# A change to a kernel

A Trainium2 kernel in raw Bass. Each change is traced through the code before it is run; then its result is given, and at the end why.

## The inputs

From the reference program:

~~~python
kernel_name = 'mk_conv_preact_d2_conv_nchw512_r4_0d3fc5'
~~~

The reference program's inputs, by name, type and shape:

~~~text
x: float32 [16, 128, 16, 16]
L0_conv_g_norm: float32 [128]
L0_conv_q_w1: float32 [128, 128]
L0_conv_q_dw: float32 [128, 1, 3, 3]
L0_conv_k_w1: float32 [128, 128]
L0_conv_k_dw: float32 [128, 1, 3, 3]
L0_conv_v_w1: float32 [128, 128]
L0_conv_v_dw: float32 [128, 1, 3, 3]
L0_conv_out_w: float32 [128, 128]
L0_conv_g_out: float32 [128]
L1_conv_w_qkv: float32 [384, 128]
L1_conv_w_dw: float32 [384, 1, 5, 5]
L1_conv_w_pw: float32 [384, 8, 1, 1]
L1_conv_w_proj: float32 [128, 256]
L1_conv_bn_gamma: float32 [128]
L1_conv_bn_beta: float32 [128]
L1_conv_bn_mean: float32 [128]
L1_conv_bn_var: float32 [128]
~~~

## The kernel

This version passes the check below. Parts that the changes do not touch are left out, as marked.

~~~python
from contextlib import ExitStack
import concourse.bass as bass
from concourse import mybir
F32 = mybir.dt.float32
F32R = mybir.dt.float32r
I32 = mybir.dt.int32
ALU = mybir.AluOpType
ACT = mybir.ActivationFunctionType
AX = mybir.AxisListType
P = 128
C = 128
B, HH, WW = 16, 16, 16
NPOS = HH * WW
PAIRS = B // 2
PC = 2 * NPOS
XL, XH = 4, 4
CG = 8
NG = 3 * C // CG
GT = C // CG
HD0 = 16
HD1 = 8
NH1 = C // HD1
K0, K1 = 3, 5
PITCH0 = WW + K0 // 2
PITCH1 = WW + K1 // 2
PAD = 16
FRONT1 = 11
TSLOTS = 4
EPS = 1e-5
ATT_EPS = 1e-15
RSQRT_MAGIC = 1597463007.0
NEWTON = 3
def conv_blocks_kernel(nc, x, g_norm, q_w1, q_dw, k_w1, k_dw, v_w1, v_dw, out_w, g_out,
                       w_qkv, w_dw, w_pw, w_proj, bn_gamma, bn_beta, bn_mean, bn_var, out):
    ctx = ExitStack()
    with ctx:
        def sb(name, shape, dt=F32):
            return ctx.enter_context(nc.sbuf_tensor(name, shape, dt))
        def sem(name):
            return ctx.enter_context(nc.semaphore(name))
        xin = sb("xin", [P, B * NPOS])
        half0 = xin[:, :].rearrange("p (i n) -> p i n", i=PAIRS)
        xres = sb("xres", [P, PAIRS, PC])
        cin = sb("cin", [P, NG, B * HH])
        cpos = sb("cpos", [P, 3, PAIRS, XL, C])
        tband = sb("tband", [P, TSLOTS, K1 * C])
        taps1 = sb("taps1", [P, NG * K1 * PITCH1])
        ring_v = sb("ring_v", [P, 2, 2, XL, C + 1])
        ctxm = sb("ctxm", [P, 2, 2, C + NH1])
        zflat = cpos[0:CG].rearrange("p t i x c -> p (t i x c)")
        Z1, W0 = 4096, 8704
        zrow0 = zflat[:, 0:2 * PAD + NG * K0 * PITCH0]
        zrow1 = zflat[:, Z1:Z1 + 2 * PAD + NG * K1 * PITCH1]
        w0t = sb("w0t", [P, 3 * C])
        owt = sb("owt", [P, C])
        w1t = sb("w1t", [P, 3 * C])
        wpt = sb("wpt", [P, 2, C])
        pw = sb("pw", [P, NG, CG])
        ident = sb("ident", [P, P])
        mean4 = sb("mean4", [P, P])
        mask16 = sb("mask16", [P, P])
        mask8 = sb("mask8", [P, P])
        mask_c = sb("mask_c", [P, CG])
        mask_b = sb("mask_b", [P, 2])
        vecs = sb("vecs", [P, 6])
        bn_inv = sb("bn_inv", [P, 1])
        bn_bias = sb("bn_bias", [P, 1])
        gstats = sb("gstats", [P, B, 6])
        gmv = sb("gmv", [P, B, 2])
        gtmp = sb("gtmp", [P, 3, B])
        newt = sb("newt", [P, 3, B])
        gn_s = sb("gn_s", [P, B])
        gn_b = sb("gn_b", [P, B])
        lstats = sb("lstats", [P, XL, 6])
        lmv = sb("lmv", [P, 2, XL, 2])
        lnt = sb("lnt", [P, 4, XL])
        ln_s = sb("ln_s", [P, 2, XL])
        ln_b = sb("ln_b", [P, 2, XL])
        kneg = sb("kneg", [P, B])
        ksum = sb("ksum", [P, B])
        krec = sb("krec", [P, B])
        qmax = sb("qmax", [P, PAIRS * XL])
        qsum = sb("qsum", [P, PAIRS * XL])
        den = sb("den", [P, 2, 2, 2, NH1])
        cflat = cpos[:, :, :, :, :].rearrange("p t i x c -> p (t i x c)")
        wst = [cflat[:, W0 + n * C:W0 + (n + 1) * C] for n in range(9)]
        wproj = cflat[:, W0 + 7 * C:W0 + 9 * C]
        pwst = cflat[:, W0 + 9 * C:W0 + 9 * C + 3 * CG].rearrange("p (t c) -> p t c", t=3)
        pwrep = cflat[:, W0 + 10 * C:W0 + 13 * C].rearrange("p (t x c) -> p t x c", t=3, x=WW)
        dwst0 = cflat[0:CG, W0 + 13 * C:W0 + 13 * C + NG * K0 * K0]
        dwst1 = cflat[0:CG, W0 + 17 * C:W0 + 17 * C + NG * K1 * K1]
        with nc.sbuf_tensor("rings", [P, 5, 2, PC], F32) as rings:
            ring_a, ring_b, ring_c, ring_d, ring_e = (rings[:, n] for n in range(5))
        band_parts = sb("band_parts", [P, TSLOTS, 2, K1 * C], F32R)
        with nc.sbuf_tensor("taps0", [P, NG * K0 * PITCH0], F32) as taps0:
            pass
        cin_parts = sb("cin_parts", [P, TSLOTS, 2, B * HH], F32R)
        bank = [ctx.enter_context(nc.psum_tensor(f"bank{n}", [P, 512], F32)) for n in range(8)]
        gn_sums = bank[3][:, 2 * C:4 * C], bank[7]
        s_x = [sem(f"x_quarter{n}_loaded") for n in range(4)]
        s_w0 = sem("block0_weights_loaded")
        s_w = sem("other_weights_loaded")
        s_dw = sem("taps_loaded")
        s_zero = sem("tap_rows_zeroed")
        s_z0 = sem("tap_rows0_ready")
        s_z1 = sem("tap_rows1_ready")
        s_t0 = sem("taps0_shifted")
        s_t1 = sem("taps1_shifted")
        s_pool = sem("pool_chain")
        s_ident = sem("identity_ready")
        s_const = sem("block_masks_ready")
        s_mask = sem("small_masks_ready")
        s_bnw = sem("bn_folded")
        s_wt = sem("weights_transposed")
        s_wte = sem("weights_out_of_psum")
        s_chain = sem("dve_chain")
        s_gnv = sem("gn_operand_ready")
        s_gnp = sem("gn_product_done")
        s_gn = sem("gn_ready")
        s_xp = sem("residual_ready")
        s_xg = sem("a_xg_ready")
        s_xgt = sem("a_xg_transposed")
        s_nrm_t = sem("a_normed_transposed")
        s_xn = sem("a_xn_ready")
        s_lmv = sem("ln_moments_ready")
        s_ln = sem("ln_ready")
        s_nrm = sem("normed_ready")
        s_qkv = sem("qkv_unit_done")
        s_cin = sem("conv_in_unit_ready")
        s_tb = sem("band_ready")
        s_hi = sem("high_parts_ready")
        s_lo = sem("low_parts_ready")
        s_grp = sem("conv_groups_done")
        s_ce = sem("conv_banks_free")
        s_qs = sem("a_q_shifted")
        s_qe = sem("a_q_exp")
        s_qn = sem("a_q_normed")
        s_kq = sem("a_kq_transposed")
        s_kn = sem("a_k_max_ready")
        s_ke = sem("a_k_exp_ready")
        s_qc = sem("a_q_channel_major")
        s_kt = sem("a_k_back_transposed")
        s_kp = sem("a_k_pos_major")
        s_vm = sem("a_v_masked")
        s_cx = sem("a_ctx_done")
        s_cm = sem("a_ctx_masked")
        s_o = sem("a_attn_done")
        s_th = sem("a_tanh_ready")
        s_sl = sem("a_silu_ready")
        s_pr = sem("a_proj_done")
        s_zt = sem("a_z_transposed")
        s_x1 = sem("x1_ready")
        s_xg1 = sem("b_xg_ready")
        s_q1 = sem("b_q_ready")
# ... lines 155 to 169 left out
        def tile(t, xl):
            return t[:, xl * P:(xl + 1) * P]
        def image(t, b):
            return t.rearrange("p (n y b) -> p n y b", b=2, y=HH)[:, :, :, b]
        def image3(t, b):
            return t.rearrange("p (l h y b) -> p l h y b", l=XL, h=XH, b=2)[:, :, :, :, b]
        def natural(t):
            return t.rearrange("p (y h l) -> p l h y", h=XH, l=XL)
        def head_q(h):
            return cpos[:, 0, :, :, h * HD0:(h + 1) * HD0].rearrange("p i x d -> p (i x) d")
# ... lines 180 to 197 left out
        def _(pool):
            g = nc.gpsimd
            links = [0]
            def link(ins):
                links[0] += 1
                ins.then_inc(s_pool, 1)
                pool.wait_ge(s_pool, links[0])
# ... lines 205 to 208 left out
            def block_diagonal(m, w):
                mw = m[:, :].rearrange("p (n w) -> p n w", w=w)
                link(g.affine_select(out=mw, in_=mw, compare_op=ALU.is_ge, fill=0.0, base=0,
                                     pattern=[[-w, P // w], [0, w]], channel_multiplier=1))
                return g.affine_select(out=mw, in_=mw, compare_op=ALU.is_ge, fill=0.0, base=w - 1,
                                       pattern=[[w, P // w], [0, w]], channel_multiplier=-1)
# ... lines 215 to 221 left out
            def layernorm(n):
# ... lines 223 to 230 left out
                for k in range(NEWTON):
                    link(g.tensor_tensor(out=t, in0=y, in1=y, op=ALU.mult))
                    link(g.tensor_tensor(out=t, in0=t, in1=w, op=ALU.mult))
                    link(g.tensor_scalar(t, t, -0.5, 1.5, ALU.mult, ALU.add))
                    if k == NEWTON - 1 and n >= 2:
                        pool.wait_ge(s_nrm, n - 1)
                    link(g.tensor_tensor(out=y if k < NEWTON - 1 else scale, in0=t, in1=y, op=ALU.mult))
# ... lines 238 to 251 left out
            def mask_v(i, ready):
                for b in range(2):
                    last = g.tensor_scalar(ring_v[:, i % 2, b, :, 0:C], cpos[:, 2, i], mask_b[:, b:b + 1], 1.0,
                                           ALU.mult, ALU.mult)
                last.then_inc(ready, 1)
# ... lines 257 to 283 left out
        def _(act):
            a = nc.scalar
            for n, w in enumerate((q_w1, k_w1, v_w1, out_w)):
                act.dma_start(wst[n], w).then_inc(s_w0, 16)
            act.dma_start(vecs[:, 0:1], g_norm.rearrange("(c a) -> c a", a=1)).then_inc(s_w0, 16)
            for t, w in enumerate((q_dw, k_dw, v_dw)):
                n = GT * K0 * K0
                act.dma_start(dwst0[:, t * n:(t + 1) * n].rearrange("c (g k) -> c g k", g=GT),
# ... lines 292 to 297 left out
            act.dma_start(pwst, w_pw.rearrange("(t p) c h w -> p t (c h w)", t=3)).then_inc(s_w, 16)
            for n, vec in enumerate((g_out, bn_gamma, bn_beta, bn_mean, bn_var)):
                act.dma_start(vecs[:, n + 1:n + 2], vec.rearrange("(c a) -> c a", a=1)).then_inc(s_w, 16)
            act.wait_ge(s_ident, 1)
# ... lines 302 to 306 left out
            def normed(n, src, dst):
                act.wait_ge(s_ln, n + 1)
                for xl in range(XL):
                    last = a.activation(tile(dst, xl), tile(src, xl), ACT.Identity,
                                        scale=ln_s[:, n % 2, xl:xl + 1], bias=ln_b[:, n % 2, xl:xl + 1])
                last.then_inc(s_nrm, 1)
            def xg(i):
                if i >= 2:
                    act.wait_ge(s_xgt, i - 1)
                for b in range(2):
                    n = 2 * i + b
                    last = a.activation(image3(ring_a[:, i % 2, :], b), natural(xin[:, n * NPOS:(n + 1) * NPOS]),
                                        ACT.Identity, scale=gn_s[:, n:n + 1], bias=gn_b[:, n:n + 1])
                last.then_inc(s_xg, 1)
            def front_normed(i):
                if i >= 2:
                    act.wait_ge(s_nrm_t, i - 1)
                normed(i, bank[i % 2][:, :], ring_b[:, i % 2, :])
            def xn(i):
                act.wait_ge(s_nrm_t, i + 1)
                if i >= 2:
                    act.wait_ge(s_qkv, 3 * (i - 1))
                a.copy(ring_c[:, i % 2, :], bank[2 + i % 2][:, :]).then_inc(s_xn, 1)
            act.wait_ge(s_gn, 1)
            xg(0)
            for step in range(PAIRS + 2):
                if 0 <= step - 2 < PAIRS:
                    xn(step - 2)
                if step + 1 < PAIRS:
                    if step + 1 == PAIRS // 2:
                        act.wait_ge(s_gn, 2)
                    xg(step + 1)
                if 0 <= step - 1 < PAIRS:
                    front_normed(step - 1)
            act.wait_ge(s_wt, 2)
            a.copy(w1t[:, :], bank[4][:, 0:3 * C])
            a.copy(pw[:, :, :].rearrange("p g c -> p (g c)"), bank[2][:, 0:3 * C])
            a.copy(wpt[:, :, :].rearrange("p t c -> p (t c)"), bank[3][:, 0:2 * C]).then_inc(s_wte, 1)
            for h in range(C // HD0):
                for b in range(2):
                    last = a.copy(image3(xres[:, h, :], b), natural(xin[:, (2 * h + b) * NPOS:(2 * h + b + 1) * NPOS]))
                last.then_inc(s_xp, 1)
                act.wait_ge(s_qs, h + 1)
                a.activation(head_q(h), head_q(h), ACT.Exp).then_inc(s_qe, 1)
            def k_exp(i):
                act.wait_ge(s_kn, i + 1)
                if i >= 2:
                    act.wait_ge(s_kt, i - 1)
                for b in range(2):
                    n = 2 * i + b
                    last = a.activation(image(ring_a[:, i % 2, :], b), image(bank[0][:, :], b), ACT.Exp,
                                        bias=kneg[:, n:n + 1], accum_out=ksum[:, n:n + 1])
                last.then_inc(s_ke, 1)
            def q_out(i):
                if i >= 2:
                    act.wait_ge(s_o, i - 1)
                a.copy(ring_b[:, i % 2, :], bank[1][:, :]).then_inc(s_qc, 1)
            def k_out(i):
                act.wait_ge(s_kt, i + 1)
                if i >= 2:
                    act.wait_ge(s_cx, i - 1)
                a.copy(ring_c[:, i % 2, :], bank[2][:, :]).then_inc(s_kp, 1)
            def tanh(i):
                act.wait_ge(s_o, i + 1)
                if i >= 2:
                    act.wait_ge(s_pr, i - 1)
                a.activation(ring_d[:, i % 2, :], bank[4][:, :], ACT.Tanh, scale=0.5).then_inc(s_th, 1)
            def z_normed(i):
                if i >= 2:
                    act.wait_ge(s_zt, i - 1)
                normed(PAIRS + i, bank[5 + i % 2][:, :], ring_e[:, i % 2, :])
            def xg1(i):
                act.wait_ge(s_gn, 3 + i // (PAIRS // 2))
                act.wait_ge(s_kt, PAIRS) if i < 2 else act.wait_ge(s_qkv, 3 * PAIRS + 3 * (i - 1))
                for b in range(2):
                    n = 2 * i + b
                    last = a.activation(image(ring_a[:, i % 2, :], b), image(xres[:, i, :], b),
                                        ACT.Identity, scale=gn_s[:, n:n + 1], bias=gn_b[:, n:n + 1])
                last.then_inc(s_xg1, 1)
            def front1(i):
                act.wait_ge(s_cin, 3 * PAIRS + 3 * i + 1)
                act.wait_ge(s_o, PAIRS) if i < 2 else act.wait_ge(s_qt1, i - 1)
                a.activation(ring_b[:, i % 2, :], bank[0][:, :], ACT.Relu).then_inc(s_q1, 1)
                act.wait_ge(s_cin, 3 * PAIRS + 3 * i + 2)
                act.wait_ge(s_cx, PAIRS) if i < 2 else act.wait_ge(s_kv, i - 1)
                a.activation(ring_c[:, i % 2, :], bank[1][:, :], ACT.Relu).then_inc(s_k1, 1)
                act.wait_ge(s_cin, 3 * PAIRS + 3 * i + 3)
                for b in range(2):
                    last = a.activation(ring_v[:, i % 2, b, :, 0:C],
                                        bank[2][:, :].rearrange("p (x c) -> p x c", x=XL),
                                        ACT.Copy, scale=mask_b[:, b:b + 1])
                last.then_inc(s_v1, 1)
            def q_out1(n):
                act.wait_ge(s_qt1, n + 1)
                act.wait_ge(s_pr, PAIRS) if n < 2 else act.wait_ge(s_num, n - 1)
                a.activation(ring_d[:, n % 2, :].rearrange("p (b n y) -> p b n y", b=2, y=HH),
                             bank[3][:, :].rearrange("p (n y b) -> p b n y", b=2, y=HH),
                             ACT.Copy if n < PAIRS else ACT.Relu).then_inc(s_qc1, 1)
            def half_out(i):
                act.wait_ge(s_ot, i + 1)
                a.copy(half0[:, i, :], bank[7][:, :]).then_inc(s_half, 1)
            for step in range(FRONT1 + PAIRS + 4):
                if 0 <= step - 3 < PAIRS:
                    tanh(step - 3)
                if 0 <= step - 1 < PAIRS:
                    q_out(step - 1)
                if 0 <= step - 5 < PAIRS:
                    z_normed(step - 5)
                if 0 <= step - 1 < PAIRS:
                    k_out(step - 1)
                if step < PAIRS:
                    k_exp(step)
                n = step - FRONT1
                if 0 <= n - 4 < PAIRS:
                    half_out(n - 4)
                if 0 <= n - 1 < PAIRS:
                    q_out1(n - 1)
                if 0 <= n + 1 < PAIRS and n + 1 != PAIRS // 2:
                    xg1(n + 1)
                if 0 <= n < PAIRS:
                    front1(n)
                if n + 1 == PAIRS // 2:
                    xg1(n + 1)
            act.wait_ge(s_num, PAIRS)
            act.wait_ge(s_ot, PAIRS)
            for g in range(NG):
                if g >= TSLOTS:
                    act.wait_ge(s_grp, NG + g + 1)
                a.copy(cin_parts[:, g % TSLOTS, 0, :], cin[:, g, :])
                act.wait_ge(s_tb, NG + g + 1)
                a.copy(band_parts[:, g % TSLOTS, 0, :], tband[:, g % TSLOTS, :]).then_inc(s_hi, 1)
            def k_relu(i):
                act.wait_ge(s_kv, PAIRS + i - 1)
                a.activation(ring_c[:, i % 2, :], cpos[:, 1, i].rearrange("p x c -> p (x c)"),
                             ACT.Relu).then_inc(s_k1, 1)
            def half1_out(i):
                act.wait_ge(s_ot, PAIRS + i + 1)
                if i >= 2:
                    act.wait_ge(s_fin, i - 1)
                a.copy(ring_a[:, i % 2, :], bank[7][:, :]).then_inc(s_half, 1)
            def y_out(i):
                act.wait_ge(s_y, i + 1)
                if i >= 2:
                    act.wait_ge(s_out[i % 2], 16 * (i // 2))
                for b in range(2):
                    last = a.copy(natural(ring_b[:, i % 2, b * NPOS:(b + 1) * NPOS]), image3(xres[:, i, :], b))
                last.then_inc(s_yp, 1)
            act.wait_ge(s_ce, 2 + NG)
            for step in range(PAIRS + 4):
                if 0 <= step - 4 < PAIRS:
                    y_out(step - 4)
                if 0 <= step - 2 < PAIRS:
                    half1_out(step - 2)
                if step < PAIRS:
                    k_relu(step)
                    q_out1(PAIRS + step)
        @block.vector
        def _(dve):
            v = nc.vector
            links = [0]
            def link(ins, meanwhile=None):
                links[0] += 1
                n = links[0]
                ins.then_inc(s_chain, 1)
                if meanwhile:
                    meanwhile.pop(0)()
                dve.wait_ge(s_chain, n)
            def rsqrt(dst, var, n, work=None):
                w, y, t = newt[:, 0, 0:n], newt[:, 1, 0:n], newt[:, 2, 0:n]
                link(v.tensor_scalar(w, var, EPS, None, ALU.add), work)
                link(v.tensor_scalar(y.bitcast(I32), w.bitcast(I32), -0.5, RSQRT_MAGIC, ALU.mult, ALU.add), work)
                for k in range(NEWTON):
                    link(v.tensor_tensor(t, y, y, ALU.mult), work)
                    link(v.scalar_tensor_tensor(out=t, in0=t, scalar=-0.5, in1=w, op0=ALU.mult, op1=ALU.mult), work)
                    link(v.scalar_tensor_tensor(out=y if k < NEWTON - 1 else dst, in0=t, scalar=1.5, in1=y,
                                                op0=ALU.add, op1=ALU.mult), work)
            def tap_rows():
                dve.wait_ge(s_dw, 16 * 4)
                for n, (zrow, st, ks, pitch, ready) in enumerate(((zrow0, dwst0, K0, PITCH0, s_z0),
                                                                  (zrow1, dwst1, K1, PITCH1, s_z1))):
                    dve.wait_ge(s_zero, n + 1)
                    rows = zrow[:, PAD:PAD + NG * ks * pitch].rearrange("c (r n) -> c r n", n=pitch)
                    v.tensor_copy(rows[:, :, 0:ks],
                                  st.rearrange("c (r k) -> c r k", k=ks)[:, :, ::-1]).then_inc(ready, 1)
            def small_masks():
                v.tensor_reduce(mask_c[:, :], ident[:, :].rearrange("p (j o) -> p o j", o=CG), op=ALU.add, axis=AX.X)
                link(v.tensor_reduce(mask_b[:, :], ident[:, :].rearrange("p (h y b) -> p b h y", h=XH, b=2),
                                     op=ALU.add, axis=AX.XY))
                for s in range(2):
                    for xl in range(XL):
                        last = v.tensor_copy(ring_v[:, s, :, xl, C], mask_b[:, :])
                last.then_inc(s_mask, 1)
            def fold_batchnorm():
                dve.wait_ge(s_w, 16 * 8)
                for t in range(3):
                    v.tensor_copy(pwrep[:, t], pwst[:, t, :].unsqueeze(1).broadcast_to([P, WW, CG]))
                rsqrt(bn_inv[:, :], vecs[:, 5:6], 1)
                link(v.tensor_tensor(bn_bias[:, :], bn_inv[:, :], vecs[:, 2:3], ALU.mult))
                v.tensor_scalar(wproj, wproj, bn_bias[:, :], None, ALU.mult).then_inc(s_bnw, 1)
                link(v.tensor_tensor(bn_inv[:, :], bn_bias[:, :], vecs[:, 4:5], ALU.mult))
                v.tensor_tensor(bn_bias[:, :], vecs[:, 3:4], bn_inv[:, :], ALU.subtract)
            def gn_aggregate(c, b0, n):
                for b in range(b0, b0 + n):
                    last = v.bn_aggr(gmv[:, b, :], gstats[:, b, :])
                last.then_inc(s_gnv, 1)
            def gn_variance(c, b0, n, ps):
                m, d = gtmp[:, 0, 0:n], gtmp[:, 1, 0:n]
                dve.wait_ge(s_gnp, 2 * c + 1)
                dve.wait_ge(s_gnv, 2 * c + 1)
                link(v.tensor_copy(m, ps[:, 0:n]))
                link(v.tensor_tensor(d, gmv[:, b0:b0 + n, 0], m, ALU.subtract))
                link(v.tensor_tensor(d, d, d, ALU.mult))
                v.tensor_tensor(gmv[:, b0:b0 + n, 1], gmv[:, b0:b0 + n, 1], d, ALU.add).then_inc(s_gnv, 1)
            def gn_scale(c, b0, n, ps):
                dve.wait_ge(s_gnp, 2 * c + 2)
                link(v.tensor_copy(gtmp[:, 2, 0:n], ps[:, B:B + n]))
                rsqrt(gn_s[:, b0:b0 + n], gtmp[:, 2, 0:n], n)
                v.scalar_tensor_tensor(out=gn_b[:, b0:b0 + n], in0=gtmp[:, 0, 0:n], scalar=-1.0,
                                       in1=gn_s[:, b0:b0 + n], op0=ALU.mult, op1=ALU.mult).then_inc(s_gn, 1)
            def moments(n, src, work):
                if n >= 1:
                    dve.wait_ge(s_lmv, n)
                for xl in range(XL):
                    last = v.bn_stats(lstats[:, xl, :], tile(src, xl))
                link(last, work)
                if n >= 2:
                    dve.wait_ge(s_ln, n - 1)
                for xl in range(XL):
                    last = v.bn_aggr(lmv[:, n % 2, xl, :], lstats[:, xl, :])
                last.then_inc(s_lmv, 1)
            def conv_in(t, i, ps):
                v.transpose(cin[:, t * GT:(t + 1) * GT, 32 * i:32 * i + 32],
                            ps[:, :].rearrange("p (x g c) -> p g x c", x=XL, c=CG)).then_inc(s_cin, 1)
            def x_stats(b0, b1):
                for b in range(b0, b1):
                    if b % 4 == 0:
                        dve.wait_ge(s_x[b // 4], 16)
                    last = v.bn_stats(gstats[:, b, :], xin[:, b * NPOS:(b + 1) * NPOS])
                return last
            link(x_stats(0, B // 2))
            gn_aggregate(0, 0, B // 2)
            gn_variance(0, 0, B // 2, bank[7])
            gn_scale(0, 0, B // 2, bank[7])
            x_stats(B // 2, 3 * B // 4)
            for step in range(PAIRS + 3):
                work = []
                if 0 <= step - 3 < PAIRS:
                    def unit(t, i=step - 3):
                        u = 3 * i + t
                        dve.wait_ge(s_qkv, u + 1)
                        conv_in(t, i, bank[4 + u % 4])
# ... lines 558 to 563 left out
                if step == 0:
                    link(x_stats(3 * B // 4, B))
                    gn_aggregate(1, B // 2, B // 2)
                if step == 1:
                    gn_variance(1, B // 2, B // 2, bank[7])
                if step == 2:
                    gn_scale(1, B // 2, B // 2, bank[7])
                if step == 3:
                    tap_rows()
# ... lines 573 to 577 left out
            def conv_out(n):
                dve.wait_ge(s_grp, TSLOTS + 2 * (n + 1))
                for j in range(2):
                    t, g = divmod((2 * n + j) % NG, GT)
                    last = v.transpose(cpos[:, t, :, :, g * CG:(g + 1) * CG],
                                       bank[n % 2][:, j * B * HH:(j + 1) * B * HH])
                last.then_inc(s_ce, 1)
            def over_head(t):
                return t[:, :].unsqueeze(2).broadcast_to([P, PAIRS * XL, HD0])
            def q_shift(h):
                dve.wait_ge(s_ce, 2 + h + 1)
                if h:
                    dve.wait_ge(s_qs, h)
                link(v.tensor_reduce(qmax[:, :], head_q(h), op=ALU.max, axis=AX.X))
                v.tensor_tensor(head_q(h), head_q(h), over_head(qmax), ALU.subtract).then_inc(s_qs, 1)
            def q_scale(h):
                dve.wait_ge(s_qe, h + 1)
                if h:
                    dve.wait_ge(s_qn, h)
                link(v.tensor_reduce(qsum[:, :], head_q(h), op=ALU.add, axis=AX.X))
                link(v.reciprocal(qsum[:, :], qsum[:, :]))
                v.tensor_tensor(head_q(h), head_q(h), over_head(qsum), ALU.mult).then_inc(s_qn, 1)
            dve.wait_ge(s_t0, 16 * WW)
            dve.wait_ge(s_t1, 16 * WW)
            heads = C // HD0
            for n in range(NG // 2):
                conv_out(n)
                if n >= 1 and (n - 1) % 2 == 0 and (n - 1) // 2 < heads:
                    q_shift((n - 1) // 2)
                if n >= 4 and n % 2 == 0 and (n - 4) // 2 < heads:
                    q_scale((n - 4) // 2)
            def k_max(i):
                dve.wait_ge(s_kq, i + 1)
                v.tensor_reduce(kneg[:, 2 * i:2 * i + 2],
                                bank[0][:, :].rearrange("p (n y b) -> p b n y", b=2, y=HH),
                                op=ALU.max, axis=AX.XY, negate=True).then_inc(s_kn, 1)
            def ctx_mask(i):
                dve.wait_ge(s_ke, i + 1)
                link(v.reciprocal(krec[:, 2 * i:2 * i + 2], ksum[:, 2 * i:2 * i + 2]))
                dve.wait_ge(s_cx, i + 1)
                if i >= 2:
                    dve.wait_ge(s_o, i - 1)
                for b in range(2):
                    last = v.scalar_tensor_tensor(
                        out=ctxm[:, i % 2, b, 0:C], in0=bank[3][:, b * C:(b + 1) * C],
                        scalar=krec[:, 2 * i + b:2 * i + b + 1], in1=mask16[:, :], op0=ALU.mult, op1=ALU.mult)
                last.then_inc(s_cm, 1)
            def silu(i):
                dve.wait_ge(s_th, i + 1)
                v.scalar_tensor_tensor(out=ring_d[:, i % 2, :], in0=ring_d[:, i % 2, :], scalar=1.0,
                                       in1=bank[4][:, :], op0=ALU.add, op1=ALU.mult).then_inc(s_sl, 1)
            def x1(i):
                dve.wait_ge(s_zt, i + 1)
                dve.wait_ge(s_xp, i + 1)
                v.scalar_tensor_tensor(out=xres[:, i, :], in0=bank[7][:, :], scalar=vecs[:, 1:2],
                                       in1=xres[:, i, :], op0=ALU.mult, op1=ALU.add).then_inc(s_x1, 1)
            def x1_stats(i):
                dve.wait_ge(s_x1, i + 1)
                for b in range(2):
                    last = v.bn_stats(gstats[:, 2 * i + b, :], image(xres[:, i, :], b))
                if i % (PAIRS // 2) == PAIRS // 2 - 1:
                    link(last)
                    gn_aggregate(2 + 2 * i // B, 2 * i + 2 - B // 2, B // 2)
            def kv_mask(n):
                dve.wait_ge(s_kv, n + 1)
                dve.wait_ge(s_o, PAIRS) if n < 2 else dve.wait_ge(s_num, n - 1)
                for b in range(2):
                    o = b * (C + 1)
                    v.tensor_tensor(ctxm[:, n % 2, b, 0:C], bank[4][:, o:o + C], mask8[:, :], ALU.mult)
                    last = v.tensor_scalar(ctxm[:, n % 2, b, C:C + NH1],
                                           mask8[:, :].rearrange("p (h d) -> p h d", d=HD1)[:, :, 0],
                                           bank[4][:, o + C:o + C + 1], None, ALU.mult)
                last.then_inc(s_kvm, 1)
            def attn_div(n):
                dve.wait_ge(s_num, n + 1)
                dve.wait_ge(s_zt, PAIRS) if n < 2 else dve.wait_ge(s_ot, n - 1)
                s = n % 2
                tiles = [bank[5 + b][:, 0:2 * (C + NH1)].rearrange("p (j c) -> p j c", j=2) for b in range(2)]
                for b in range(2):
                    last = v.tensor_scalar(den[:, s, b, :, :], tiles[b][:, :, C:C + NH1], ATT_EPS, None, ALU.add)
                link(last)
                dv = den[:, s, :, :, :].rearrange("p b j h -> p (b j h)")
                link(v.reciprocal(dv, dv))
                for b in range(2):
                    last = v.tensor_tensor(
                        ring_e[:, s, 2 * b * C:2 * (b + 1) * C].rearrange("p (j h d) -> p j h d", j=2, d=HD1),
                        tiles[b][:, :, 0:C].rearrange("p j (h d) -> p j h d", d=HD1),
                        den[:, s, b, :, :].unsqueeze(3).broadcast_to([P, 2, NH1, HD1]), ALU.mult)
                last.then_inc(s_div, 1)
            for step in range(FRONT1 + PAIRS + 3):
                work = []
                n = step - FRONT1
                if 0 <= step - 6 < PAIRS:
                    work.append(lambda: x1(step - 6))
                if step == FRONT1 - 1:
                    gn_variance(2, 0, B // 2, gn_sums[0])
                if n == PAIRS // 2 - 1:
                    gn_variance(3, B // 2, B // 2, gn_sums[1])
                if 0 <= step - 4 < PAIRS:
                    dve.wait_ge(s_pr, step - 4 + 1)
                    moments(PAIRS + step - 4, bank[5 + step % 2][:, :], work)
                for left in work:
                    left()
                if 0 <= step - 3 < PAIRS:
                    silu(step - 3)
                if 0 <= step - 2 < PAIRS:
                    ctx_mask(step - 2)
                if 0 <= step - 6 < PAIRS:
                    x1_stats(step - 6)
                if step < PAIRS:
                    k_max(step)
                if 0 <= n - 3 < PAIRS:
                    attn_div(n - 3)
                if 0 <= n - 2 < PAIRS:
                    kv_mask(n - 2)
                if step == FRONT1 - 1:
                    gn_scale(2, 0, B // 2, gn_sums[0])
                if n == PAIRS // 2 - 1:
                    gn_scale(3, B // 2, B // 2, gn_sums[1])
                if 0 <= n < PAIRS:
                    for t in range(3):
                        dve.wait_ge(s_qkv, 3 * PAIRS + 3 * n + t + 1)
                        conv_in(t, n, bank[t])
            def low_parts(g):
                if g >= TSLOTS:
                    dve.wait_ge(s_grp, NG + g + 1)
                dve.wait_ge(s_hi, g + 1)
                for part, whole in ((cin_parts, cin[:, g, :]), (band_parts, tband[:, g % TSLOTS, :])):
                    last = v.tensor_tensor(part[:, g % TSLOTS, 1, :], whole,
                                           part[:, g % TSLOTS, 0, :].bitcast(F32), ALU.subtract)
                last.then_inc(s_lo, 1)
            dve.sem_inc(s_lo, TSLOTS)
            for g in range(3):
                low_parts(g)
            for n in range(NG // 2, NG):
                for g in (2 * (n - NG // 2) + 3, 2 * (n - NG // 2) + 4):
                    if g < NG:
                        low_parts(g)
                conv_out(n)
            def y(i):
                dve.wait_ge(s_fin, i + 1)
                for b in range(2):
                    r = image(xres[:, i, :], b)
                    last = v.scalar_tensor_tensor(
                        out=r, in0=bank[2][:, b * NPOS:(b + 1) * NPOS].rearrange("p (n y) -> p n y", y=HH),
                        scalar=bn_bias[:, :], in1=r, op0=ALU.add, op1=ALU.add)
                last.then_inc(s_y, 1)
            for step in range(PAIRS + 3):
                if 0 <= step - 3 < PAIRS:
                    y(step - 3)
                if 0 <= step - 1 < PAIRS:
                    attn_div(PAIRS + step - 1)
                if step < PAIRS:
                    kv_mask(PAIRS + step)
        @block.tensor
        def _(pe):
            t_ = nc.tensor
            def transposes(dst, src):
                for xl in range(XL):
                    last = t_.transpose(tile(dst, xl), src(xl), ident[:, :])
                return last
            def product(dst, stationary, moving, start=True, stop=True):
                return t_.matmul(dst, stationary, moving, start=start, stop=stop, skip_group_check=True)
            def gn_mean(c, k, b0, n, ps):
                pe.wait_ge(s_gnv, 2 * c + k + 1)
                product(ps[:, B * k:B * k + n], mean4[:, :], gmv[:, b0:b0 + n, k]).then_inc(s_gnp, 1)
            pe.wait_ge(s_const, 1)
            for k in range(2):
                gn_mean(0, k, 0, B // 2, bank[7])
            pe.wait_ge(s_ident, 1)
            pe.wait_ge(s_w0, 16 * 5)
# ... lines 749 to 752 left out
            for step in range(PAIRS + 3):
# ... lines 754 to 765 left out
                if 0 <= step - 3 < PAIRS:
                    i = step - 3
                    pe.wait_ge(s_xn, i + 1)
                    for t in range(3):
# ... lines 770 to 772 left out
                        if u == 3:
                            pe.wait_ge(s_gn, 2)
                        for xl in range(XL):
                            last = product(tile(bank[4 + u % 4], xl), tile(ring_c[:, i % 2, :], xl),
                                           w0t[:, t * C:(t + 1) * C])
                        last.then_inc(s_qkv, 1)
                if step == 1:
                    gn_mean(1, 0, B // 2, B // 2, bank[7])
                if step == 2:
                    gn_mean(1, 1, B // 2, B // 2, bank[7])
            pe.wait_ge(s_xn, PAIRS)
            pe.wait_ge(s_bnw, 1)
# ... lines 785 to 813 left out
            def conv_in_parts():
                order = [K1 // 2] + [k for k in range(K1) if k != K1 // 2]
                with pe.Fori(0, NG // TSLOTS) as it:
                    for j in range(TSLOTS):
# ... lines 818 to 820 left out
                        for q_band, q_in in ((0, 0), (0, 1), (1, 0)):
# ... lines 822 to 826 left out
                            for k in order:
                                dy = k - K1 // 2
                                lo, hi = max(0, -dy), min(HH, HH - dy)
                                last = product(dst[:, :, 2 * lo:2 * hi],
                                               band_parts[:, j, q_band, k * C:(k + 1) * C],
                                               src[:, :, 2 * (lo + dy):2 * (hi + dy)],
                                               start=(q_band, q_in, k) == (0, 0, K1 // 2),
                                               stop=q_band == 1 and k == order[-1])
                        last.then_inc(s_grp, 1)
            def kq_transpose(i):
                if i == 0:
                    pe.wait_ge(s_ce, 2 + NG // 2)
                    pe.wait_ge(s_qn, C // HD0)
                else:
                    pe.wait_ge(s_ke, i)
                    pe.wait_ge(s_qc, i)
                transposes(bank[0], lambda xl: cpos[:, 1, i, xl])
                transposes(bank[1], lambda xl: cpos[:, 0, i, xl]).then_inc(s_kq, 1)
            def k_back(i):
                pe.wait_ge(s_ke, i + 1)
                if i >= 1:
                    pe.wait_ge(s_kp, i)
                transposes(bank[2], lambda xl: tile(ring_a[:, i % 2, :], xl)).then_inc(s_kt, 1)
            def context(i):
                pe.wait_ge(s_kp, i + 1)
                pe.wait_ge(s_vm, i + 1)
                if i >= 1:
                    pe.wait_ge(s_cm, i)
                for xl in range(XL):
                    last = product(bank[3][:, 0:2 * C], tile(ring_c[:, i % 2, :], xl), ring_v[:, i % 2, :, xl, 0:C],
                                   start=xl == 0, stop=xl == XL - 1)
                last.then_inc(s_cx, 1)
            def attend(i):
                pe.wait_ge(s_cm, i + 1)
                pe.wait_ge(s_qc, i + 1)
                if i >= 1:
                    pe.wait_ge(s_sl, i)
                for b in range(2):
                    last = product(image(bank[4][:, :], b), ctxm[:, i % 2, b, 0:C], image(ring_b[:, i % 2, :], b))
                last.then_inc(s_o, 1)
            def project(i):
                pe.wait_ge(s_sl, i + 1)
                if i >= 2:
                    pe.wait_ge(s_nrm, PAIRS + i - 1)
                for xl in range(XL):
                    last = product(tile(bank[5 + i % 2], xl), tile(ring_d[:, i % 2, :], xl), owt[:, :])
                last.then_inc(s_pr, 1)
            def z_transpose(i):
                pe.wait_ge(s_nrm, PAIRS + i + 1)
                if i >= 1:
                    pe.wait_ge(s_x1, i)
                transposes(bank[7], lambda xl: tile(ring_e[:, i % 2, :], xl)).then_inc(s_zt, 1)
            pe.wait_ge(s_wte, 2)
            def qkv1(i):
                pe.wait_ge(s_xg1, i + 1)
                w = w1t[:, :].rearrange("p (h t e) -> p t h e", t=3, e=HD1)
                for t, (free, free0) in enumerate(((s_q1, s_qc), (s_k1, s_kp), (s_v1, s_kp))):
                    if i == 0:
                        pe.wait_ge(s_ke, PAIRS)
                        pe.wait_ge(free0, PAIRS)
                    else:
                        pe.wait_ge(free, i)
                    for xl in range(XL):
                        last = product(tile(bank[t], xl), tile(ring_a[:, i % 2, :], xl), w[:, t])
                    last.then_inc(s_qkv, 1)
            def q_transpose1(n, src):
                if n == 0:
                    pe.wait_ge(s_cm, PAIRS)
                    pe.wait_ge(s_gn, 3)
                else:
                    pe.wait_ge(s_qc1, n)
                transposes(bank[3], src).then_inc(s_qt1, 1)
            def kv_product(n):
                pe.wait_ge(s_k1, n + 1)
                pe.wait_ge(s_v1, n + 1)
                if n == 0:
                    pe.wait_ge(s_sl, PAIRS)
                else:
                    pe.wait_ge(s_kvm, n)
                for xl in range(XL):
                    last = product(bank[4][:, 0:2 * (C + 1)], tile(ring_c[:, n % 2, :], xl), ring_v[:, n % 2, :, xl, :],
                                   start=xl == 0, stop=xl == XL - 1)
                last.then_inc(s_kv, 1)
            def attend1(n):
                pe.wait_ge(s_kvm, n + 1)
                pe.wait_ge(s_qc1, n + 1)
                if n == 0:
                    pe.wait_ge(s_nrm, 2 * PAIRS)
                else:
                    pe.wait_ge(s_div, n)
                for b in range(2):
                    for j in range(2):
                        last = product(bank[5 + b][:, j * (C + NH1):(j + 1) * (C + NH1)],
                                       tile(ring_d[:, n % 2, :], 2 * b + j), ctxm[:, n % 2, b, :])
                last.then_inc(s_num, 1)
            def o_transpose(n):
                pe.wait_ge(s_div, n + 1)
                if n == 0:
                    pe.wait_ge(s_gn, 4)
                else:
                    pe.wait_ge(s_half, n)
                transposes(bank[7], lambda xl: tile(ring_e[:, n % 2, :], xl)).then_inc(s_ot, 1)
            for step in range(FRONT1 + PAIRS + 4):
                n = step - FRONT1
                if step == FRONT1 - 1:
                    gn_mean(2, 0, 0, B // 2, gn_sums[0])
                if n == PAIRS // 2 - 1:
                    pe.wait_ge(s_x1, PAIRS)
                    gn_mean(3, 0, B // 2, B // 2, gn_sums[1])
                if 0 <= step - 6 < PAIRS:
                    z_transpose(step - 6)
                if 0 <= step - 4 < PAIRS:
                    project(step - 4)
                if 0 <= step - 3 < PAIRS:
                    attend(step - 3)
                if 0 <= step - 2 < PAIRS:
                    context(step - 2)
                if 0 <= step - 1 < PAIRS:
                    k_back(step - 1)
                if step < PAIRS:
                    kq_transpose(step)
                if step == FRONT1 - 1:
                    gn_mean(2, 1, 0, B // 2, gn_sums[0])
                if 0 <= n - 4 < PAIRS:
                    o_transpose(n - 4)
                if 0 <= n - 3 < PAIRS:
                    attend1(n - 3)
                if 0 <= n - 2 < PAIRS:
                    kv_product(n - 2)
                if n == PAIRS // 2 - 1:
                    gn_mean(3, 1, B // 2, B // 2, gn_sums[1])
                if 0 <= n - 1 < PAIRS:
                    pe.wait_ge(s_q1, n)
                    q_transpose1(n - 1, lambda xl: tile(ring_b[:, (n - 1) % 2, :], xl))
                if 0 <= n < PAIRS:
                    qkv1(n)
            pe.wait_ge(s_v1, PAIRS)
            conv_in_parts()
            def final(i):
                pe.wait_ge(s_half, PAIRS + i + 1)
                if i >= 1:
                    pe.wait_ge(s_y, i)
                product(bank[2][:, :], wpt[:, 0, :], half0[:, i, :], stop=False)
                product(bank[2][:, :], wpt[:, 1, :], ring_a[:, i % 2, :], start=False).then_inc(s_fin, 1)
            pe.wait_ge(s_ce, 2 + NG)
            for step in range(PAIRS + 3):
                if 0 <= step - 3 < PAIRS:
                    final(step - 3)
                if 0 <= step - 2 < PAIRS:
                    o_transpose(PAIRS + step - 2)
                if 0 <= step - 1 < PAIRS:
                    attend1(PAIRS + step - 1)
                if step < PAIRS:
                    q_transpose1(PAIRS + step, lambda xl: cpos[:, 0, step, xl])
                    kv_product(PAIRS + step)
_INS = ["x", "L0_conv_g_norm", "L0_conv_q_w1", "L0_conv_q_dw", "L0_conv_k_w1", "L0_conv_k_dw", "L0_conv_v_w1",
        "L0_conv_v_dw", "L0_conv_out_w", "L0_conv_g_out", "L1_conv_w_qkv", "L1_conv_w_dw", "L1_conv_w_pw",
        "L1_conv_w_proj", "L1_conv_bn_gamma", "L1_conv_bn_beta", "L1_conv_bn_mean", "L1_conv_bn_var"]
def kernel(**inputs):
    import numpy as _np
    import concourse.bacc as _bacc
    from concourse import mybir as _mybir
    from concourse.bass_utils import run_bass_kernel_spmd as _run
    nc = _bacc.Bacc("TRN2", target_bir_lowering=False, num_devices=1)
    arrays, args = {}, []
    for name in _INS:
        a = _np.ascontiguousarray(inputs[name])
        arrays[f"in_{name}_dram"] = a
        args.append(nc.dram_tensor(f"in_{name}_dram", a.shape, _mybir.dt.from_np(a.dtype), kind="ExternalInput").ap())
    shape = inputs["x"].shape
    args.append(nc.dram_tensor("out_dram", shape, _mybir.dt.float32, kind="ExternalOutput").ap())
    conv_blocks_kernel(nc, *args)
    r = _run(nc, [arrays], core_ids=[0])
    return r.results[0]["out_dram"]
~~~

## The check

Each version is built for the chip and then run in the instruction-level simulator with its race detector on. The run must end, and the outputs must be finite and agree with the reference within bounds. A version can fail by a data race, a semaphore race, a deadlock, NaN or inf, wrong values, a read of memory that it has not written, or a refusal by the build. The simulator fills memory that was never written with NaN and refuses most reads of bytes that still belong to an earlier tile. The race detector takes semaphore waits and drains, with what follows from them, as order. Queue order serves between TensorE's matmuls and transposes, except in the row-tile case below; on another engine it does not order a compute instruction's write after an earlier compute instruction's read, whatever the distance. It also counts as data races, when nothing orders them, two engines on one PSUM bank and 32-partition quadrant, reads included; two matmuls from different row tiles of one tiling mode into one bank and quadrant; and two Pool instructions in which different Q7 cores both read or both write the same 16 partitions, the cores being counted from each operand's start partition. A wait on an engine's compute instruction covers its earlier compute instructions. Most reads of SBUF or PSUM bytes last written under another tensor's name are refused, padding included.

## Change 1, to the kernel above

~~~diff
--- before.py
+++ after.py
@@ -25,6 +25,7 @@
 PITCH1 = WW + K1 // 2
 PAD = 16
 FRONT1 = 11
+GN1 = ((0, 2, 8), (2, 5, 11), (5, 8, 14))
 TSLOTS = 4
 EPS = 1e-5
 ATT_EPS = 1e-15
@@ -96,7 +97,7 @@
             pass
         cin_parts = sb("cin_parts", [P, TSLOTS, 2, B * HH], F32R)
         bank = [ctx.enter_context(nc.psum_tensor(f"bank{n}", [P, 512], F32)) for n in range(8)]
-        gn_sums = bank[3][:, 2 * C:4 * C], bank[7]
+        gn_sums = bank[0], bank[4], bank[7]
         s_x = [sem(f"x_quarter{n}_loaded") for n in range(4)]
         s_w0 = sem("block0_weights_loaded")
         s_w = sem("other_weights_loaded")
@@ -376,7 +377,7 @@
                     act.wait_ge(s_zt, i - 1)
                 normed(PAIRS + i, bank[5 + i % 2][:, :], ring_e[:, i % 2, :])
             def xg1(i):
-                act.wait_ge(s_gn, 3 + i // (PAIRS // 2))
+                act.wait_ge(s_gn, 3 + [i < i1 for i0, i1, _ in GN1].index(True))
                 act.wait_ge(s_kt, PAIRS) if i < 2 else act.wait_ge(s_qkv, 3 * PAIRS + 3 * (i - 1))
                 for b in range(2):
                     n = 2 * i + b
@@ -417,15 +418,13 @@
                 if step < PAIRS:
                     k_exp(step)
                 n = step - FRONT1
+                if 0 <= n - 1 < PAIRS:
+                    q_out1(n - 1)
                 if 0 <= n - 4 < PAIRS:
                     half_out(n - 4)
-                if 0 <= n - 1 < PAIRS:
-                    q_out1(n - 1)
-                if 0 <= n + 1 < PAIRS and n + 1 != PAIRS // 2:
-                    xg1(n + 1)
                 if 0 <= n < PAIRS:
                     front1(n)
-                if n + 1 == PAIRS // 2:
+                if 0 <= n + 1 < PAIRS:
                     xg1(n + 1)
             act.wait_ge(s_num, PAIRS)
             act.wait_ge(s_ot, PAIRS)
@@ -635,9 +634,10 @@
                 dve.wait_ge(s_x1, i + 1)
                 for b in range(2):
                     last = v.bn_stats(gstats[:, 2 * i + b, :], image(xres[:, i, :], b))
-                if i % (PAIRS // 2) == PAIRS // 2 - 1:
-                    link(last)
-                    gn_aggregate(2 + 2 * i // B, 2 * i + 2 - B // 2, B // 2)
+                for c, (i0, i1, _) in enumerate(GN1):
+                    if i == i1 - 1:
+                        link(last)
+                        gn_aggregate(2 + c, 2 * i0, 2 * (i1 - i0))
             def kv_mask(n):
                 dve.wait_ge(s_kv, n + 1)
                 dve.wait_ge(s_o, PAIRS) if n < 2 else dve.wait_ge(s_num, n - 1)
@@ -669,10 +669,9 @@
                 n = step - FRONT1
                 if 0 <= step - 6 < PAIRS:
                     work.append(lambda: x1(step - 6))
-                if step == FRONT1 - 1:
-                    gn_variance(2, 0, B // 2, gn_sums[0])
-                if n == PAIRS // 2 - 1:
-                    gn_variance(3, B // 2, B // 2, gn_sums[1])
+                for c, (i0, i1, at) in enumerate(GN1):
+                    if step == at + 1:
+                        gn_scale(2 + c, 2 * i0, 2 * (i1 - i0), gn_sums[c])
                 if 0 <= step - 4 < PAIRS:
                     dve.wait_ge(s_pr, step - 4 + 1)
                     moments(PAIRS + step - 4, bank[5 + step % 2][:, :], work)
@@ -690,10 +689,9 @@
                     attn_div(n - 3)
                 if 0 <= n - 2 < PAIRS:
                     kv_mask(n - 2)
-                if step == FRONT1 - 1:
-                    gn_scale(2, 0, B // 2, gn_sums[0])
-                if n == PAIRS // 2 - 1:
-                    gn_scale(3, B // 2, B // 2, gn_sums[1])
+                for c, (i0, i1, at) in enumerate(GN1):
+                    if step == at:
+                        gn_variance(2 + c, 2 * i0, 2 * (i1 - i0), gn_sums[c])
                 if 0 <= n < PAIRS:
                     for t in range(3):
                         dve.wait_ge(s_qkv, 3 * PAIRS + 3 * n + t + 1)
@@ -892,7 +890,6 @@
             def q_transpose1(n, src):
                 if n == 0:
                     pe.wait_ge(s_cm, PAIRS)
-                    pe.wait_ge(s_gn, 3)
                 else:
                     pe.wait_ge(s_qc1, n)
                 transposes(bank[3], src).then_inc(s_qt1, 1)
@@ -900,7 +897,7 @@
                 pe.wait_ge(s_k1, n + 1)
                 pe.wait_ge(s_v1, n + 1)
                 if n == 0:
-                    pe.wait_ge(s_sl, PAIRS)
+                    pe.wait_ge(s_gn, 4)
                 else:
                     pe.wait_ge(s_kvm, n)
                 for xl in range(XL):
@@ -922,17 +919,15 @@
             def o_transpose(n):
                 pe.wait_ge(s_div, n + 1)
                 if n == 0:
-                    pe.wait_ge(s_gn, 4)
+                    pe.wait_ge(s_gn, 5)
                 else:
                     pe.wait_ge(s_half, n)
                 transposes(bank[7], lambda xl: tile(ring_e[:, n % 2, :], xl)).then_inc(s_ot, 1)
             for step in range(FRONT1 + PAIRS + 4):
                 n = step - FRONT1
-                if step == FRONT1 - 1:
-                    gn_mean(2, 0, 0, B // 2, gn_sums[0])
-                if n == PAIRS // 2 - 1:
-                    pe.wait_ge(s_x1, PAIRS)
-                    gn_mean(3, 0, B // 2, B // 2, gn_sums[1])
+                for c, (i0, i1, at) in enumerate(GN1):
+                    if step == at + 1:
+                        gn_mean(2 + c, 1, 2 * i0, 2 * (i1 - i0), gn_sums[c])
                 if 0 <= step - 6 < PAIRS:
                     z_transpose(step - 6)
                 if 0 <= step - 4 < PAIRS:
@@ -945,19 +940,19 @@
                     k_back(step - 1)
                 if step < PAIRS:
                     kq_transpose(step)
-                if step == FRONT1 - 1:
-                    gn_mean(2, 1, 0, B // 2, gn_sums[0])
-                if 0 <= n - 4 < PAIRS:
-                    o_transpose(n - 4)
+                for c, (i0, i1, at) in enumerate(GN1):
+                    if step == at:
+                        pe.wait_ge((s_ke, s_sl, s_x1)[c], PAIRS)
+                        gn_mean(2 + c, 0, 2 * i0, 2 * (i1 - i0), gn_sums[c])
                 if 0 <= n - 3 < PAIRS:
                     attend1(n - 3)
                 if 0 <= n - 2 < PAIRS:
                     kv_product(n - 2)
-                if n == PAIRS // 2 - 1:
-                    gn_mean(3, 1, B // 2, B // 2, gn_sums[1])
                 if 0 <= n - 1 < PAIRS:
                     pe.wait_ge(s_q1, n)
                     q_transpose1(n - 1, lambda xl: tile(ring_b[:, (n - 1) % 2, :], xl))
+                if 0 <= n - 4 < PAIRS:
+                    o_transpose(n - 4)
                 if 0 <= n < PAIRS:
                     qkv1(n)
             pe.wait_ge(s_v1, PAIRS)
~~~

### Trace

1. Hunks in order.
- `GN1 = ((0, 2, 8), (2, 5, 11), (5, 8, 14))`: three block-1 groupnorm chunks c = 0, 1, 2 over pairs 0-1, 2-4, 5-7, started at steps 8, 11, 14.
- `gn_sums` becomes `bank[0], bank[4], bank[7]`.
- `xg1(i)` waits `s_gn` 3 (i<2), 4 (i<5), 5 otherwise.
- ACT step order: `q_out1(n-1)`, `half_out(n-4)`, `front1(n)`, `xg1(n+1)`.
- `x1_stats`: `gn_aggregate` at i = 1, 4, 7.
- DVE: `gn_scale` at the top of step at+1, `gn_variance` after `kv_mask` of step at.
- `q_transpose1(0)` loses `s_gn` 3; `kv_product(0)` waits `s_gn` 4 instead of `s_sl`; `o_transpose(0)` waits `s_gn` 5.
- PE: `gn_mean` k=1 at the top of step at+1, k=0 after `kq_transpose` of step at behind `(s_ke, s_sl, s_x1)[c] >= 8`; `o_transpose` moves after `q_transpose1`.

2. Counts. DVE runs aggregates at steps 7, 10, 13 (`x1_stats(step-6)`), variances at 8, 11, 14, scales at 9, 12, 15. `s_gnv` stands at 4 after block 0, then goes 5 (aggregate 2), 6 (variance 2), 7, 8, 9, 10. `gn_mean` waits `2*c + k + 1` = 5, 6, 7, 8, 9, 10: matching. `s_gnp` reaches 5 to 10 in the same order; `s_gn` 3, 4, 5 at steps 9, 12, 15. Image ranges are (0,4), (4,6), (10,6); PSUM columns 0:n and 16:16+n fit. `gtmp[:,0]` is written at 8, read at 9, rewritten at 11 behind linked waits.

3. Chunk 0 on bank[0]. Does `gn_mean(2,0)` at PE step 8 meet the readers of `kq_transpose(7)`? ACT `k_exp(7)` is covered by `s_ke >= 8`. DVE `k_max(7)` is covered through `act.wait_ge(s_kn, i + 1)` ahead of `k_exp(7)`. `gn_mean(2,1)` waits `s_gnv` 6, which the last instruction of `gn_variance` posts after its read `ps[:, 0:n]`. The next writer is `qkv1(0)` at step 11: `s_xg1 >= 1` follows `xg1(0)`, which waits `s_gn` 3, posted after the linked copy from `ps[:, B:B + n]`. bank[0] is ordered throughout.

4. Chunk 1 on bank[4]. The last `attend(7)` is at step 10; its readers are `tanh(7)` and `silu(7)`. `s_sl >= 8` covers `silu(7)`, which waited `s_th` 8. `gn_mean(3,0)` at PE step 11 precedes `qkv1(0)` in the queue and needs `s_gnv` 7 from DVE step 10: available. `kv_product(0)` at step 13 waits `s_gn` 4, after the read by `gn_scale(3)`; the dropped `s_sl` wait is still executed by PE at step 11. `kv_mask(0)` reads later, after `s_kv` 1.

5. Chunk 2 on bank[7]. `z_transpose(7)` is at step 13; `x1(7)` posts `s_x1` 8; `gn_mean(4,0)` at PE step 14 waits for it. `o_transpose(0)` at step 15 waits `s_gn` 5, so the read in `gn_scale(4)` is finished. The dropped `s_gn` 3 in `q_transpose1` guarded bank[3], which no longer holds sums; `s_cm >= 8` still covers the `ctx_mask` reads.

6. Cycle over steps 8-9? PE step 8: z_transpose(2), project(4), attend(5), context(6), k_back(7), `gn_mean(2,0)`. DVE step 8: moments, silu(5), ctx_mask(6), then `gn_variance(2)` needing `s_gnp` 5; every PE item ahead needs only DVE work of step 7 or earlier. PE step 9 opens with `gn_mean(2,1)` needing `s_gnv` 6, DVE step 9 with `gn_scale(2)` needing `s_gnp` 6. Both resolve. The `layernorm` callers on Pool are left out; the `moments` order feeding them is unchanged.

7. Steps 10-13. ACT step 10 (n=-1): `xg1(0)` needs `s_gn` 3 and `s_kt` 8, both met. ACT step 11: `front1(0)` needs `s_cin` 25-27 from DVE step 11, after `gn_variance(3)`, which needs `s_gnp` 7 from PE step 11, then `qkv1(0)`. `xg1(1)` follows. PE step 12: `gn_mean(3,1)`, z_transpose(6), `q_transpose1(0)`, `qkv1(1)` needing `s_xg1` 2 and `s_q1`, `s_k1`, `s_v1` ≥ 1, all from ACT step 11. ACT step 12: z_normed(7), `q_out1(0)`, `front1(1)`, `xg1(2)` needing `s_gn` 4 (DVE top of step 12) and `s_qkv` 27. No wait points forward in another queue's later step.

8. Steps 14-15. PE 14: `gn_mean(4,0)`, `attend1(0)` (`s_kvm` 1 from DVE 13, `s_nrm` 16 from ACT 12), `kv_product(1)`, `q_transpose1(2)` (`s_qc1` 2 from ACT 13), `qkv1(3)` (`s_xg1` 4 from ACT 13). DVE 14: `attn_div(0)`, `kv_mask(1)`, `gn_variance(4)`, conv_in(3). PE 15: `gn_mean(4,1)`, `attend1(1)`, `kv_product(2)`, `q_transpose1(3)` (`s_q1` 4 from ACT 14), `o_transpose(0)` (`s_div` 1, `s_gn` 5), `qkv1(4)`. DVE 15: `gn_scale(4)` first, then `attn_div(1)` waits `s_num` 2 and `s_zt` 8. ACT 15: `q_out1(3)` needs `s_qt1` 4 and `s_num` 2, `half_out(0)` needs `s_ot` 1, `front1(4)`, `xg1(5)` needs `s_gn` 5. All are produced upstream.

9. The moved `o_transpose`. DVE 16 `attn_div(2)` waits `s_ot` 1 (PE 15). PE 16 `attend1(2)` waits `s_div` 2 (DVE 15); `o_transpose(1)` waits `s_half` 1 (ACT 15). DVE 17 `attn_div(3)` waits `s_ot` 2 from PE 16, before overwriting `ring_e` slot 1. The last, `o_transpose(7)` at step 22, needs `s_div` 8 (DVE 21) and `s_half` 7 (ACT 21); PE runs 23 steps, ACT `half_out(7)` at step 22 follows. The pipeline drains.

10. Early writes to `gn_s`/`gn_b`, `gstats`, `gmv`. `gn_scale(2)` writes images 0-3, last read by ACT `xg(i)` long before; DVE has since waited `s_qe`, `s_ke`, which cover ACT's earlier instructions. Images 4-9 are written at step 12 while `xg1(0)`, `xg1(1)` read columns 0-3: disjoint. Images 10-15 at step 15 against columns 0-9: disjoint. `gn_mean` k=1 reads `gmv[.,1]` after `s_gnv` from the variance write. `newt` is shared by `gn_scale` calls only through linked waits; the last `rsqrt` op is linked. The final `gn_b` instruction of `gn_scale(2)` reads `gtmp[:,0]`; the rewrite at step 11 follows linked waits on later DVE instructions, which cover it.

11. `xg1(i)` on `ring_a`: the moved call still waits `s_qkv >= 24 + 3*(i-1)` for i ≥ 2, covering `qkv1(i-2)`, and `s_kt` 8 for i < 2. `xres[:, i]` reads follow `s_gn`, which follows `x1_stats(i)` and its `s_x1` wait. Each `gn_mean` product has `start=True`, so no stale bits matter; the Trainium skill, PSUM — Partial Sum Buffer, states that such a matmul clears bits, not data, and column 0:n has been read by then anyway. Later groups in banks 0, 4, 7 open with `start` set.

12. Semaphore races. `s_gnv` increments 5 and 6 are separated by `dve.wait_ge(s_gnv, 2*c+1)`; 6 and 7 by linked waits in `gn_scale`. `s_gnp` is posted by matmuls, completing in order. `s_gn` posts are three steps apart.

13. Weighing. No fault follows from the printed lines: counts agree, three reused banks are each guarded on entry and exit, and the reordered queues show no cycle. The riskiest new access is `kv_product(0)` writing bank[4] while `gn_scale(3)` reads it, closed by `pe.wait_ge(s_gn, 4)`; next is `gn_mean(2,0)` on bank[0], closed by `s_ke >= 8`. The forecast is a pass.

Verdict before the run: it passes the check (chance of passing: 85 in 100).

### Result

The version passed the check.

## Why change 1 passed

A near version failed with a data race:

~~~text
PsumBankConflict: PSUM bank conflict (core 0): DVE READ(bank3) and the earlier PE WRITE(bank3) both use PSUM bank 3, partitions 0-31, and nothing orders them: the earlier instruction is PE instruction #489 and engine DVE is only synchronized with PE instructions through #484.
Prior Instruction I-3719 :  PE Matmult wait:S[gn_operand_ready]>=5 out=[dt.float32@bank3_set+384:[[512, 128], [1, 4]]] in=[dt.float32@gmv_set:[[32, 128], [2, 4]], dt.float32@mean4_set:[[128, 128], [1, 128]]] start_tensor_calc=True stop_tensor_calc=True tile_size=(128, 128) tile_position=(0, 0)  update:S[gn_product_done]++1
[cut]
~~~

From that version to this one (the hunks that bear on the fault; 7 others are left out):

~~~diff
--- before.py
+++ after.py
@@ -98,5 +98,5 @@
         cin_parts = sb("cin_parts", [P, TSLOTS, 2, B * HH], F32R)
         bank = [ctx.enter_context(nc.psum_tensor(f"bank{n}", [P, 512], F32)) for n in range(8)]
-        gn_sums = bank[3][:, 3 * C:4 * C], bank[4][:, 3 * C:4 * C], bank[4][:, 3 * C:4 * C]
+        gn_sums = bank[0], bank[4], bank[7]
         s_x = [sem(f"x_quarter{n}_loaded") for n in range(4)]
         s_w0 = sem("block0_weights_loaded")
@@ -943,9 +943,6 @@
                 for c, (i0, i1, at) in enumerate(GN1):
                     if step == at:
-                        if c:
-                            pe.wait_ge(s_sl, PAIRS)
+                        pe.wait_ge((s_ke, s_sl, s_x1)[c], PAIRS)
                         gn_mean(2 + c, 0, 2 * i0, 2 * (i1 - i0), gn_sums[c])
-                if 0 <= n - 4 < PAIRS:
-                    o_transpose(n - 4)
                 if 0 <= n - 3 < PAIRS:
                     attend1(n - 3)
~~~

The tightest spot is `gn_mean(2,0)` at PE step 8, while block 0 is still using its banks. The deciding rule, from the Trainium skill, PSUM — Partial Sum Buffer, is that two engines on one bank and quadrant collide even at different columns; the message applies the same rule.

The near version put these sums in `bank[3][:, 3 * C:4 * C]`, and `if c:` left chunk 0 without a bank wait. The message's matmul (`gn_operand_ready>=5`, offset 384, 4 columns) is this one. The DVE read is likely `ctx_mask(6)`: it waits `s_cx` 7 from `context(6)`, and #484 plus the four transposes of `k_back(7)` puts the product at #489. `s_gnv` 5 comes from DVE step 7, before that read, so nothing orders the two.

The original kernel also kept sums in bank[3], but its `s_gnv` 5 was posted by `x1_stats(3)` at step 9, after the last `ctx_mask(7)`.

Here chunk 0 uses `bank[0]`, whose last block-0 writer is `kq_transpose(7)`. `pe.wait_ge((s_ke, s_sl, s_x1)[c], PAIRS)` covers `k_exp(7)` and, through `act.wait_ge(s_kn, i + 1)`, `k_max(7)`. The same line frees bank[4] after `silu(7)` and bank[7] after `x1(7)`. On the chip: not run.

The trace in hindsight. Step 3 decided it: `s_ke >= 8` frees bank[0] for `gn_mean(2,0)`, with steps 4 and 5 doing the same for banks 4 and 7. Step 13 ranked that access second, behind `kv_product(0)`; the near version's run failed at the chunk-0 product, on entry to its bank. Steps 6 to 9 rested partly on left-out Pool lines, which post `s_ln` and `s_vm`; step 6 flagged only the `layernorm` callers. The pass settles, for the simulator, that no cycle runs through them.

To carry over. When a small PSUM product is moved to an earlier step, check that the wait ahead of it covers every other engine's last read of the whole bank, spare columns included, and that no reader of the old contents is still to come.
